# Attention: softmax denominator sums folded in two steps on GpSimd, and the head-output evacuation split into a masking step and a folding step

A Trainium2 kernel in raw Bass, reviewed for correctness before it was run.

## The reference

~~~python
import numpy as np
import jax
import jax.numpy as jnp
def _softmax(x, axis=-1):
    return jax.nn.softmax(x, axis=axis)
def _gelu(x):
    return jax.nn.gelu(x, approximate=True)
def _silu(x):
    return jax.nn.silu(x)
def _sigmoid(x):
    return jax.nn.sigmoid(x)
def _layernorm(x, axis=-1, eps=1e-05):
    m = jnp.mean(x, axis=axis, keepdims=True)
    v = jnp.var(x, axis=axis, keepdims=True)
    return (x - m) / jnp.sqrt(v + eps)
def _scatter_add(tgt, idx, src, axis=0):
    return tgt.at[idx].add(src)
def _segment_sum(src, seg, n):
    return jax.ops.segment_sum(src, seg, n)
kernel_name = 'mk_perceiver_d1_seqx_r4_1b18ce'
def setup_inputs(seed: int=0):
    np.random.seed(seed)
    _w = jnp.asarray
    def _rec_inputs():
        import jax
        import jax.numpy as jnp
        _rk = jax.random.key(seed)
        x = -0.0002928 + 1 * jax.random.normal(jax.random.fold_in(_rk, 1), (16, 64, 256), jnp.float32)
        _lenS = 64 - jax.random.randint(jax.random.fold_in(_rk, 7), (16,), 0, max(1, 64 // 4) + 1, jnp.int32)
        _lenS2 = 1601 - jax.random.randint(jax.random.fold_in(_rk, 8), (16,), 0, max(1, 1601 // 4) + 1, jnp.int32)
        _ctx_1024P = jax.random.normal(jax.random.fold_in(_rk, 11), (16, 16, 256), jnp.float32)
        _ctx_1024c = jax.random.dirichlet(jax.random.fold_in(_rk, 511), 0.3 * jnp.ones((16,), jnp.float32), (16, 1601))
        _ctx_1024t = jnp.einsum('bsk,bkd->bsd', _ctx_1024c, _ctx_1024P)
        _ctx_1024t = _ctx_1024t * jax.lax.rsqrt(jnp.mean(jnp.square(_ctx_1024t)) + 1e-12) * 0.953939
        ctx_1024 = -1.39393e-06 + 0.999914 * (_ctx_1024t + 0.3 * jax.random.normal(jax.random.fold_in(_rk, 611), (16, 1601, 256), jnp.float32))
        return (x, ctx_1024)
    x, ctx_1024 = _rec_inputs()
    def _L0_xattn_setup():
        import jax, jax.numpy as jnp
        import numpy as np
        import math
        D_MODEL = 256
        N_HEADS = 16
        D_HEAD = D_MODEL // N_HEADS
        key = jax.random.key(seed)
        ks = jax.random.split(key, 11)
        N, L, S = (2, 512, 512)
        inp = {'queries': jax.random.normal(ks[0], (N, L, D_MODEL), dtype=jnp.float32), 'keys': jax.random.normal(ks[1], (N, S, D_MODEL), dtype=jnp.float32), 'values': jax.random.normal(ks[2], (N, S, D_MODEL), dtype=jnp.float32), 'Wq': jax.random.normal(ks[3], (D_MODEL, N_HEADS * D_HEAD), dtype=jnp.float32) / math.sqrt(D_MODEL), 'bq': jnp.zeros((N_HEADS * D_HEAD,), dtype=jnp.float32), 'Wk': jax.random.normal(ks[4], (D_MODEL, N_HEADS * D_HEAD), dtype=jnp.float32) / math.sqrt(D_MODEL), 'bk': jnp.zeros((N_HEADS * D_HEAD,), dtype=jnp.float32), 'Wv': jax.random.normal(ks[5], (D_MODEL, N_HEADS * D_HEAD), dtype=jnp.float32) / math.sqrt(D_MODEL), 'bv': jnp.zeros((N_HEADS * D_HEAD,), dtype=jnp.float32), 'Wo': jax.random.normal(ks[6], (N_HEADS * D_HEAD, D_MODEL), dtype=jnp.float32) / math.sqrt(N_HEADS * D_HEAD), 'bo': jnp.zeros((D_MODEL,), dtype=jnp.float32)}
        return inp
    _L0_xattn_all = _L0_xattn_setup()
    _L0_xattn_in = {k: v for k, v in _L0_xattn_all.items() if k in ('Wq', 'bq', 'Wk', 'bk', 'Wv', 'bv', 'Wo', 'bo')}
    del _L0_xattn_all
    def _L0_attn_setup():
        import jax, jax.numpy as jnp
        import numpy as np
        DIM = 256
        D_STATE = 64
        D_CONV = 4
        EXPAND = 2
        D_INNER = DIM * EXPAND
        N_HEADS = D_INNER // 64
        HEAD_DIM = D_INNER // N_HEADS
        B_SZ = 1
        SEQ = 256
        D_IN_PROJ = 2 * D_INNER + 2 * D_STATE + N_HEADS
        EPS = 1e-06
        key = jax.random.key(seed)
        ks = jax.random.split(key, 9)
        x = jax.random.normal(ks[0], (B_SZ, SEQ, DIM), jnp.float32)
        W_in = jax.random.normal(ks[1], (D_IN_PROJ, DIM), jnp.float32) / np.sqrt(DIM)
        W_conv = jax.random.normal(ks[2], (D_INNER, 1, D_CONV), jnp.float32) / np.sqrt(D_CONV)
        b_conv = 0.01 * jax.random.normal(ks[3], (D_INNER,), jnp.float32)
        A_log = jnp.log(jnp.arange(1, D_STATE + 1, dtype=jnp.float32)) * jnp.ones((N_HEADS, HEAD_DIM, D_STATE), jnp.float32)
        D = jnp.ones((N_HEADS, HEAD_DIM), jnp.float32) + 0.01 * jax.random.normal(ks[4], (N_HEADS, HEAD_DIM), jnp.float32)
        dt_bias = 0.1 * jax.random.normal(ks[5], (N_HEADS,), jnp.float32)
        norm_w = jnp.ones((D_INNER,), jnp.float32) + 0.01 * jax.random.normal(ks[6], (D_INNER,), jnp.float32)
        W_out = jax.random.normal(ks[7], (DIM, D_INNER), jnp.float32) / np.sqrt(D_INNER)
        return {'x': x, 'W_in': W_in, 'W_conv': W_conv, 'b_conv': b_conv, 'A_log': A_log, 'D': D, 'dt_bias': dt_bias, 'norm_w': norm_w, 'W_out': W_out}
    _L0_attn_all = _L0_attn_setup()
    _L0_attn_in = {k: v for k, v in _L0_attn_all.items() if k in ('W_in', 'W_conv', 'b_conv', 'A_log', 'D', 'dt_bias', 'norm_w', 'W_out')}
    del _L0_attn_all
    def _L0_ffn_setup():
        import jax, jax.numpy as jnp
        import numpy as np
        D = 256
        E = 12
        HS = 2 * D
        HR = 3 * D
        TAU = 1.5
        def _geglu(h):
            a, g = jnp.split(h, 2, axis=-1)
            return a * jax.nn.gelu(g, approximate=False)
        key = jax.random.key(seed)
        ks = jax.random.split(key, 12)
        def xavier(k, shape):
            fan_in, fan_out = (shape[-2], shape[-1])
            lim = jnp.sqrt(6.0 / (fan_in + fan_out))
            return jax.random.uniform(k, shape, jnp.float32, -lim, lim)
        x = jax.random.normal(ks[0], (2, 256, D), jnp.float32)
        Ws1 = xavier(ks[1], (D, 2 * HS))
        bs1 = jnp.zeros((2 * HS,), jnp.float32)
        Ws2 = xavier(ks[2], (HS, D))
        bs2 = jnp.zeros((D,), jnp.float32)
        We1 = xavier(ks[3], (E, D, 2 * HR))
        be1 = jnp.zeros((E, 2 * HR), jnp.float32)
        We2 = xavier(ks[4], (E, HR, D))
        be2 = jnp.zeros((E, D), jnp.float32)
        Wr = xavier(ks[5], (D, E))
        br = jnp.zeros((E,), jnp.float32)
        return {'x': x, 'Ws1': Ws1, 'bs1': bs1, 'Ws2': Ws2, 'bs2': bs2, 'We1': We1, 'be1': be1, 'We2': We2, 'be2': be2, 'Wr': Wr, 'br': br}
    _L0_ffn_all = _L0_ffn_setup()
    _L0_ffn_in = {k: v for k, v in _L0_ffn_all.items() if k in ('Ws1', 'bs1', 'Ws2', 'bs2', 'We1', 'be1', 'We2', 'be2', 'Wr', 'br')}
    del _L0_ffn_all
    return {'x': x, 'ctx_1024': ctx_1024, 'L0_xattn_Wq': _L0_xattn_in['Wq'], 'L0_xattn_bq': _L0_xattn_in['bq'], 'L0_xattn_Wk': _L0_xattn_in['Wk'], 'L0_xattn_bk': _L0_xattn_in['bk'], 'L0_xattn_Wv': _L0_xattn_in['Wv'], 'L0_xattn_bv': _L0_xattn_in['bv'], 'L0_xattn_Wo': _L0_xattn_in['Wo'], 'L0_xattn_bo': _L0_xattn_in['bo'], 'L0_attn_W_in': _L0_attn_in['W_in'], 'L0_attn_W_conv': _L0_attn_in['W_conv'], 'L0_attn_b_conv': _L0_attn_in['b_conv'], 'L0_attn_A_log': _L0_attn_in['A_log'], 'L0_attn_D': _L0_attn_in['D'], 'L0_attn_dt_bias': _L0_attn_in['dt_bias'], 'L0_attn_norm_w': _L0_attn_in['norm_w'], 'L0_attn_W_out': _L0_attn_in['W_out'], 'L0_ffn_Ws1': _L0_ffn_in['Ws1'], 'L0_ffn_bs1': _L0_ffn_in['bs1'], 'L0_ffn_Ws2': _L0_ffn_in['Ws2'], 'L0_ffn_bs2': _L0_ffn_in['bs2'], 'L0_ffn_We1': _L0_ffn_in['We1'], 'L0_ffn_be1': _L0_ffn_in['be1'], 'L0_ffn_We2': _L0_ffn_in['We2'], 'L0_ffn_be2': _L0_ffn_in['be2'], 'L0_ffn_Wr': _L0_ffn_in['Wr'], 'L0_ffn_br': _L0_ffn_in['br']}
def reference(x, ctx_1024, L0_xattn_Wq, L0_xattn_bq, L0_xattn_Wk, L0_xattn_bk, L0_xattn_Wv, L0_xattn_bv, L0_xattn_Wo, L0_xattn_bo, L0_attn_W_in, L0_attn_W_conv, L0_attn_b_conv, L0_attn_A_log, L0_attn_D, L0_attn_dt_bias, L0_attn_norm_w, L0_attn_W_out, L0_ffn_Ws1, L0_ffn_bs1, L0_ffn_Ws2, L0_ffn_bs2, L0_ffn_We1, L0_ffn_be1, L0_ffn_We2, L0_ffn_be2, L0_ffn_Wr, L0_ffn_br):
    import jax
    import jax.numpy as jnp
    def _L0_xattn_ref(queries, keys, values, Wq, bq, Wk, bk, Wv, bv, Wo, bo):
        import jax, jax.numpy as jnp
        import numpy as np
        import math
        D_MODEL = 256
        N_HEADS = 16
        D_HEAD = D_MODEL // N_HEADS
        N, L, _ = queries.shape
        S = keys.shape[1]
        H, D = (N_HEADS, D_HEAD)
        q = (queries @ Wq + bq).reshape(N, L, H, D)
        k = (keys @ Wk + bk).reshape(N, S, H, D)
        v = (values @ Wv + bv).reshape(N, S, H, D)
        sm = jnp.einsum('nlhd,nshd->nlhs', q, k) / math.sqrt(D)
        sm = jax.nn.softmax(sm, axis=1)
        attn = jnp.einsum('nlhs,nshd->nlhd', sm, v).reshape(N, L, H * D)
        return attn @ Wo + bo
    def _L0_attn_ref(x, W_in, W_conv, b_conv, A_log, D, dt_bias, norm_w, W_out):
        import jax, jax.numpy as jnp
        import numpy as np
        DIM = 256
        D_STATE = 64
        D_CONV = 4
        EXPAND = 2
        D_INNER = DIM * EXPAND
        N_HEADS = D_INNER // 64
        HEAD_DIM = D_INNER // N_HEADS
        B_SZ = 1
        SEQ = 256
        D_IN_PROJ = 2 * D_INNER + 2 * D_STATE + N_HEADS
        EPS = 1e-06
        Bsz, L, _ = x.shape
        zxBCdt = x @ W_in.T
        z, xin, Bm, Cm, dt = jnp.split(zxBCdt, [D_INNER, 2 * D_INNER, 2 * D_INNER + D_STATE, 2 * D_INNER + 2 * D_STATE], axis=-1)
        xc = jnp.transpose(xin, (0, 2, 1))
        xc = jax.lax.conv_general_dilated(xc, W_conv, window_strides=(1,), padding=[(D_CONV - 1, 0)], feature_group_count=D_INNER, dimension_numbers=('NCH', 'OIH', 'NCH'))
        xc = xc + b_conv[None, :, None]
        xin = jax.nn.silu(jnp.transpose(xc, (0, 2, 1)))
        xh = xin.reshape(Bsz, L, N_HEADS, HEAD_DIM)
        A = -jnp.exp(A_log)
        dt = jax.nn.softplus(dt + dt_bias)
        def step(h_state, ins):
            x_t, dt_t, B_t, C_t = ins
            a = jnp.exp(dt_t[:, :, None, None] * A[None])
            h_state = a * h_state + B_t[:, None, None, :] * x_t[..., None]
            y_t = jnp.einsum('bhdn,bn->bhd', h_state, C_t)
            return (h_state, y_t)
        h0 = jnp.zeros((Bsz, N_HEADS, HEAD_DIM, D_STATE), x.dtype)
        xs = (jnp.moveaxis(xh, 1, 0), jnp.moveaxis(dt, 1, 0), jnp.moveaxis(Bm, 1, 0), jnp.moveaxis(Cm, 1, 0))
        _, ys = jax.lax.scan(step, h0, xs)
        y = jnp.moveaxis(ys, 0, 1)
        y = y + xh * D[None, None]
        y = y.reshape(Bsz, L, D_INNER)
        y = y * jax.nn.silu(z)
        rms = jnp.sqrt(jnp.mean(y * y, axis=-1, keepdims=True) + EPS)
        y = y / rms * norm_w
        return y @ W_out.T
    def _L0_ffn_ref(x, Ws1, bs1, Ws2, bs2, We1, be1, We2, be2, Wr, br):
        import jax, jax.numpy as jnp
        import numpy as np
        D = 256
        E = 12
        HS = 2 * D
        HR = 3 * D
        TAU = 1.5
        def _geglu(h):
            a, g = jnp.split(h, 2, axis=-1)
            return a * jax.nn.gelu(g, approximate=False)
        B, T, Dm = x.shape
        xf = x.reshape(-1, Dm)
        ys = _geglu(xf @ Ws1 + bs1) @ Ws2 + bs2
        logits = (xf @ Wr + br) / TAU
        top_val, top_idx = jax.lax.top_k(logits, 2)
        top_w = jax.nn.softmax(top_val, axis=-1)
        onehot = jax.nn.one_hot(top_idx, E, dtype=x.dtype)
        w = jnp.einsum('nke,nk->ne', onehot, top_w)
        h = jnp.einsum('nd,edh->enh', xf, We1) + be1[:, None, :]
        act = _geglu(h)
        yE = jnp.einsum('enh,ehd->end', act, We2) + be2[:, None, :]
        yr = jnp.einsum('end,ne->nd', yE, w)
        return (ys + yr).reshape(B, T, Dm)
    x = x + _L0_xattn_ref(_layernorm(x, axis=-1), ctx_1024, ctx_1024, L0_xattn_Wq, L0_xattn_bq, L0_xattn_Wk, L0_xattn_bk, L0_xattn_Wv, L0_xattn_bv, L0_xattn_Wo, L0_xattn_bo)
    x = x + _L0_attn_ref(_layernorm(x, axis=-1), L0_attn_W_in, L0_attn_W_conv, L0_attn_b_conv, L0_attn_A_log, L0_attn_D, L0_attn_dt_bias, L0_attn_norm_w, L0_attn_W_out)
    x = x + _L0_ffn_ref(_layernorm(x, axis=-1), L0_ffn_Ws1, L0_ffn_bs1, L0_ffn_Ws2, L0_ffn_bs2, L0_ffn_We1, L0_ffn_be1, L0_ffn_We2, L0_ffn_be2, L0_ffn_Wr, L0_ffn_br)
    return x
_drawn_inputs = setup_inputs
def setup_inputs(seed=0):
    import zlib
    import numpy as np
    out = dict(_drawn_inputs(seed))
    spreads = {'L0_xattn_bq': (0.0, 2.0),
     'L0_xattn_bk': (0.0, 0.1),
     'L0_xattn_bv': (0.0, 0.1),
     'L0_xattn_bo': (0.0, 0.8),
     'L0_ffn_bs1': (0.0, 0.8),
     'L0_ffn_bs2': (0.0, 2.0),
     'L0_ffn_be1': (0.0, 0.8),
     'L0_ffn_be2': (0.0, 2.0),
     'L0_ffn_br': (0.0, 0.8)}
    factors = {'L0_attn_b_conv': 8.0,
     'L0_attn_D': 8.0,
     'L0_attn_dt_bias': 8.0,
     'L0_attn_norm_w': 8.0,
     'L0_ffn_Ws1': 3.128,
     'L0_ffn_Ws2': 3.169,
     'L0_ffn_We1': 5.673,
     'L0_ffn_We2': 5.657,
     'L0_ffn_Wr': 5.595}
    for name, (base, spread) in spreads.items():
        noise = np.random.default_rng([zlib.crc32(name.encode()), seed]).standard_normal(out[name].shape)
        drawn = base * np.exp(spread * noise) if base else spread * noise
        out[name] = jnp.asarray(drawn.astype(out[name].dtype))
    for name, factor in factors.items():
        out[name] = (out[name] * factor).astype(out[name].dtype)
    return out
~~~

## The kernel before

This version passed the check below.

Parts that the change does not touch are left out, as marked.

~~~python
from contextlib import ExitStack
import numpy as np
import concourse.bass as bass
from concourse import mybir
F32 = mybir.dt.float32
F32R = mybir.dt.float32r
BF16 = mybir.dt.bfloat16
U32 = mybir.dt.uint32
ALU = mybir.AluOpType
ACT = mybir.ActivationFunctionType
AX_X = mybir.AxisListType.X
P = 128
NB, L, D = 16, 64, 256
TOK = NB * L
TT = TOK // P
KD = D // P
LN_EPS = 1e-5
S = 1601
H, DH = 16, 16
ROWS = [P] * (S // P) + [S % P]
NT = len(ROWS)
HC = P // DH
HQ = 4
KCH = [(i * 267, min(267, S - i * 267)) for i in range(6)]
NK = KD * len(KCH)
SLOTS = 5
SLOT = [k for _ in range(4) for k in range(4)] + [k for _ in range(2) for k in range(5)]
SUM_LAG = 2
LAG = 3
DI, NS, NH, HD = 512, 64, 8, 64
XC = DI // P
UNITS = P // 2
RMS_EPS = 1e-6
FAR = 2.0 ** 100
A_MIN = 1e-25
E, HR, HS = 12, 768, 512
TAU = 1.5
RTILES = (2 * TOK + E * (P - 1)) // P
BUFS = 3
# ... lines 40 to 51 left out
def load_inputs(nc, d, sb):
    with ExitStack() as ctx:
        loaded = ctx.enter_context(nc.semaphore("l_loaded"))
        made = ctx.enter_context(nc.semaphore("l_made"))
        chain = ctx.enter_context(nc.semaphore("l_chain"))
# ... lines 57 to 75 left out
        def _(dve):
            dve.wait_ge(made, 7)
            for i in range(HQ):
                for c in range(KD):
                    ins = nc.vector.tensor_reduce(sb["qmask"][:, c * HQ + i:c * HQ + i + 1], sb["hmask"][:, i::HQ],
                                                  AX_X, ALU.add)
            ins.then_inc(chain, 1)
def layer_norm(nc, sb, tag, xln=None):
    with ExitStack() as ctx:
        stats = ctx.enter_context(nc.sbuf_tensor(f"{tag}_stats", [P, TT, 6], F32))
        mv = ctx.enter_context(nc.sbuf_tensor(f"{tag}_mv", [P, TT, 2], F32))
        vare = ctx.enter_context(nc.sbuf_tensor(f"{tag}_vare", [P, TT], F32))
        rstd = ctx.enter_context(nc.sbuf_tensor(f"{tag}_rstd", [P, TT], F32))
        if xln is None:
            xln = ctx.enter_context(nc.sbuf_tensor(f"{tag}_xln", [P, TT, D], F32))
        ps = ctx.enter_context(nc.psum_tensor(f"{tag}_ps", [P, 4, 512], F32))
        chain = ctx.enter_context(nc.semaphore(f"{tag}_chain"))
        var_ready = ctx.enter_context(nc.semaphore(f"{tag}_var_ready"))
        rstd_ready = ctx.enter_context(nc.semaphore(f"{tag}_rstd_ready"))
        xln_ready = ctx.enter_context(nc.semaphore(f"{tag}_xln_ready"))
        turned = ctx.enter_context(nc.semaphore(f"{tag}_turned"))
        copied = ctx.enter_context(nc.semaphore(f"{tag}_copied"))
        block = ctx.enter_context(nc.Block())
        @block.vector
        def _(dve):
# ... lines 101 to 106 left out
            c.wait()
            nc.vector.tensor_scalar(vare[:, :], mv[:, :, 1], LN_EPS, None, ALU.add).then_inc(var_ready, 1)
            dve.wait_ge(rstd_ready, 1)
            for t in range(TT):
                nc.vector.tensor_scalar(xln[:, t, :], sb["x"][:, t, :], mv[:, t, 0:1], rstd[:, t:t + 1],
                                        ALU.subtract, ALU.mult).then_inc(xln_ready, 1)
        @block.gpsimd
        def _(pool):
# ... lines 115 to 144 left out
SSM_LOADS = 14
# ... lines 146 to 161 left out
def query_projection(nc, d, sb, a, m, ssm_loaded, slots_cleared):
    with ExitStack() as ctx:
        wq = ctx.enter_context(nc.sbuf_tensor("wq", [P, KD, D], F32))
        bq = ctx.enter_context(nc.sbuf_tensor("bq", [P, KD], F32))
        q = ctx.enter_context(nc.sbuf_tensor("q", [P, KD, TOK], F32))
        bqs = ctx.enter_context(nc.sbuf_tensor("bqs", [P, KD], F32))
        ps = ctx.enter_context(nc.psum_tensor("q_ps", [P, 4, 512], F32))
        loaded = ctx.enter_context(nc.semaphore("q_loaded"))
        rest = ctx.enter_context(nc.semaphore("q_rest"))
        scaled = ctx.enter_context(nc.semaphore("q_scaled"))
        done = ctx.enter_context(nc.semaphore("q_done"))
        high = ctx.enter_context(nc.semaphore("q_high"))
        made = ctx.enter_context(nc.semaphore("q_made"))
# ... lines 175 to 179 left out
        def _(sp):
# ... lines 181 to 188 left out
            sp.dma_start(d["x_slots"].rearrange("(t p) d -> p t d", p=P),
                         sb["zeros"][:, :].unsqueeze(1).broadcast_to([P, RTILES, D])).then_inc(slots_cleared, 16)
            sp.wait_ge(rest, 96)
        @block.tensor
# ... lines 193 to 219 left out
                part = a["qTh"][:, m, n * 512:(n + 1) * 512].bitcast(F32)
                nc.vector.tensor_tensor(a["qTl"][:, m, n * 512:(n + 1) * 512], q[:, m, n * 512:(n + 1) * 512],
                                        part, ALU.subtract)
def attention(nc, d, sb, a):
    with ExitStack() as ctx:
        def sbuf(name, shape, dt=F32):
            return ctx.enter_context(nc.sbuf_tensor(name, shape, dt))
        def sem(name):
            return ctx.enter_context(nc.semaphore(name))
        ctxT = [sbuf(f"ctxT{b}", [P, KD, S]) for b in range(2)]
        kT = [[sbuf(f"kT{b}{part}", [P, KD, S], F32R) for part in "hl"] for b in range(2)]
        qbd = [[sbuf(f"qbd{b}{part}", [P, KD, HC, L], F32R) for part in "hl"] for b in range(2)]
        prob = sbuf("prob", [P, SLOTS, H, L])
        mx = sbuf("mx", [P, SLOTS, H])
        vb = sbuf("vb", [P, SLOTS, D])
        half = sbuf("half", [P, 2, H, L // 2])
        z = sbuf("z", [P, 2, H])
        rz = sbuf("rz", [P, 2, H])
        vn = sbuf("vn", [P, SLOTS, D])
        otmp = sbuf("otmp", [P, KD, HQ, L])
        ps_s = [ctx.enter_context(nc.psum_tensor(f"ps_s{i}", [P, 2, 512], F32)) for i in range(2)]
        ps_v = ctx.enter_context(nc.psum_tensor("ps_v", [P, 512], F32))
        ps_k = [ctx.enter_context(nc.psum_tensor(f"ps_k{i}", [P, 512], F32)) for i in range(2)]
        ps_o = ctx.enter_context(nc.psum_tensor("ps_o", [P, 512], F32))
        ctx_loaded = [sem("ctx_loaded0"), sem("ctx_loaded1")]
        qbd_ready = sem("qbd_ready")
        k_product = sem("k_product")
        kh_ready = sem("kh_ready")
        kT_ready = sem("kT_ready")
        v_product = sem("v_product")
        vb_ready = sem("vb_ready")
        scores_ready = sem("scores_ready")
        max_ready = sem("max_ready")
        sub_ready = sem("sub_ready")
        exp_ready = sem("exp_ready")
        half_ready = sem("half_ready")
        z_ready = sem("z_ready")
        rz_ready = sem("rz_ready")
        vn_ready = sem("vn_ready")
        pv_done = sem("pv_done")
        o_ready = sem("o_ready")
        o_half = sem("o_half")
        o_read = sem("o_read")
        block = ctx.enter_context(nc.Block())
        def pairs(eng, batch, tail=None):
            for par in range(2):
                batch(par, par)
            with eng.Fori(1, NB // 2 - 1) as it:
                for par in range(2):
                    batch(it * 2 + par, par)
            for par in range(2):
                batch(NB - 2 + par, par)
            if tail:
                tail()
        def is_first(n):
            return isinstance(n, int) and n == 0
        def is_last(n):
            return isinstance(n, int) and n == NB - 1
        def before(t, par, back):
            i = (NT * par + t - back) % (2 * NT)
            return ROWS[i % NT], SLOT[i], i % 2
        @block.sync
        def _(sp):
            def batch(n, par):
                if not (isinstance(n, int) and n < 2):
                    sp.wait_ge(v_product, (n - 1) * NT)
                sp.dma_start(ctxT[par][:, :, :], d["ctxT"][n].rearrange("(c p) s -> p c s", p=P))\
# ... lines 287 to 289 left out
        def _(pool):
            def spread_part(n, par, j):
                c, part = j // 2, j % 2
                src = (a["qTh"], a["qTl"])[part]
                pool.tensor_tensor(
                    qbd[par][part][:, c, :, :],
                    src[:, c, bass.ds(n * L, L)].bitcast(F32).unsqueeze(1).broadcast_to([P, HC, L]),
                    sb["hmask"][:, :].unsqueeze(2).broadcast_to([P, HC, L]), ALU.mult).then_inc(qbd_ready, 1)
            def scale_values(g, par, t):
                rows, slot, i = before(t, par, SUM_LAG)
                pool.wait_ge(rz_ready, g + 1)
                pool.wait_ge(vb_ready, g + 1)
                if not (isinstance(g, int) and g < 4):
                    pool.wait_ge(pv_done, g - 3)
                pool.tensor_tensor(vn[0:rows, slot, :].rearrange("p (h e) -> p h e", h=H),
                                   vb[0:rows, slot, :].rearrange("p (h e) -> p h e", h=H),
                                   rz[0:rows, i, :].unsqueeze(2).broadcast_to([rows, H, DH]), ALU.mult)\
                    .then_inc(vn_ready, 1)
            def batch(n, par):
                if is_first(n):
                    for j in range(2 * KD):
                        spread_part(0, 0, j)
                for t in range(NT):
                    g = n * NT + t
                    rows, slot, i = before(t, par, 0)
                    if not (isinstance(g, int) and g < SUM_LAG):
                        scale_values(g - SUM_LAG, par, t)
                    pool.wait_ge(exp_ready, g + 1)
                    if not (isinstance(g, int) and g < 2):
                        pool.wait_ge(z_ready, g - 1)
                    pool.tensor_tensor(half[0:rows, i, :, :], prob[0:rows, slot, :, 0:L // 2],
                                       prob[0:rows, slot, :, L // 2:L], ALU.add).then_inc(half_ready, 1)
                    if t in (5, 7, 9, 11) and not is_last(n):
                        spread_part(n + 1, 1 - par, (t - 5) // 2)
            def tail():
                for k in range(SUM_LAG):
                    scale_values(NB * NT - SUM_LAG + k, 0, k)
            pairs(pool, batch, tail)
        @block.scalar
        def _(act):
            def keys(n, par, j):
                m, (s0, w) = j % KD, KCH[j // KD]
                act.wait_ge(k_product, n * NK + j + 1)
                nc.scalar.activation(kT[par][0][:, m, s0:s0 + w], ps_k[j % 2][:, 0:w], ACT.Identity,
                                     bias=a["bk"][:, m:m + 1]).then_inc(kh_ready, 1)
            def batch(n, par):
                if is_first(n):
                    for j in range(NK):
                        keys(0, 0, j)
                for t in range(NT):
                    g = n * NT + t
                    rows, slot, _ = before(t, par, 0)
                    if t < NK and not is_last(n):
                        keys(n + 1, 1 - par, t)
                    act.wait_ge(sub_ready, g + 1)
                    nc.scalar.activation(prob[0:rows, slot, :, :], prob[0:rows, slot, :, :], ACT.Exp)\
                        .then_inc(exp_ready, 1)
            pairs(act, batch)
        @block.tensor
        def _(pe):
            def keys(n, par, j):
                m, (s0, w) = j % KD, KCH[j // KD]
                if j == 0:
                    pe.wait_ge(ctx_loaded[par], (n - par) * 8 + 16)
                if not (is_first(n) and j < 2):
                    pe.wait_ge(kT_ready, n * NK + j - 1)
                for k in range(KD):
                    ins = nc.tensor.matmul(ps_k[j % 2][:, 0:w], a["wk"][:, k, m * P:(m + 1) * P],
                                           ctxT[par][:, k, s0:s0 + w], start=(k == 0), stop=(k == KD - 1))
                ins.then_inc(k_product, 1)
            def values_product(g, n, par, t, back):
                rows, slot, i = before(t, par, back)
                tile = (NT * par + t - back) % NT
                pe.wait_ge(vn_ready, g + 1)
                if tile == 0 and not is_first(n):
                    pe.wait_ge(o_read, n)
                for q in range(H // HQ):
                    j, c = q % 2, q // 2
                    ins = nc.tensor.matmul(ps_o[64 * j:64 * j + 64, c * HQ * L:(c + 1) * HQ * L],
                                           vn[0:rows, slot, HQ * DH * q:HQ * DH * (q + 1)],
                                           prob[0:rows, slot, HQ * q:HQ * (q + 1), :].rearrange("p h l -> p (h l)"),
                                           start=(tile == 0 and c == 0), stop=(tile == NT - 1),
                                           skip_group_check=True)
                ins.then_inc(pv_done, 1)
            def batch(n, par):
                if is_first(n):
                    for j in range(NK):
                        keys(0, 0, j)
                for t in range(NT):
                    g = n * NT + t
                    rows, slot, i = before(t, par, 0)
                    s0 = t * P
                    if not (isinstance(g, int) and g < 1):
                        pe.wait_ge(vb_ready, g)
                    for k in range(KD):
# ... lines 385 to 387 left out
                    if t == 0:
                        pe.wait_ge(kT_ready, n * NK + NK)
                        pe.wait_ge(qbd_ready, (n + 1) * 2 * KD)
                    if not (isinstance(g, int) and g < 2):
                        pe.wait_ge(sub_ready, g - 1)
                    for c in range(KD):
                        for kp, qp in ((0, 0), (0, 1), (1, 0)):
                            ins = nc.tensor.matmul(ps_s[i][0:rows, c, :], kT[par][kp][:, c, s0:s0 + rows],
                                                   qbd[par][qp][:, c, :, :].rearrange("p h l -> p (h l)"),
                                                   start=(kp == qp), stop=(kp == 1))
                    ins.then_inc(scores_ready, 1)
                    if t < NK and not is_last(n):
                        keys(n + 1, 1 - par, t)
                    if not (isinstance(g, int) and g < LAG):
                        values_product(g - LAG, n - 1 if t < LAG else n, par, t, LAG)
            def tail():
                for k in range(LAG):
                    values_product(NB * NT - LAG + k, NB - 1, 0, k, LAG)
            pairs(pe, batch, tail)
        @block.vector
        def _(dve):
            def sum_tile(g, par, t):
                rows, slot, i = before(t, par, SUM_LAG)
                dve.wait_ge(half_ready, g + 1)
                if not (isinstance(g, int) and g < 2):
                    dve.wait_ge(rz_ready, g - 1)
                nc.vector.tensor_reduce(z[0:rows, i, :], half[0:rows, i, :, :], AX_X, ALU.add).then_inc(z_ready, 1)
            def invert_tile(g, par, t):
                rows, slot, i = before(t, par, SUM_LAG)
                dve.wait_ge(z_ready, g + 1)
                if not (isinstance(g, int) and g < 2):
                    dve.wait_ge(vn_ready, g - 1)
                nc.vector.reciprocal(rz[0:rows, i, :], z[0:rows, i, :]).then_inc(rz_ready, 1)
            def take_output(n):
                o = ps_o[:, :].rearrange("p (c i l) -> p (c i) l", c=KD, i=HQ)
                dve.wait_ge(pv_done, n * NT + NT)
                if not is_first(n):
                    dve.wait_ge(o_read, n)
                nc.vector.tensor_tensor(
                    otmp[:, :, :, :].rearrange("p c i l -> p (c i) l"), o,
                    sb["qmask"][:, :].unsqueeze(2).broadcast_to([P, KD * HQ, L]), ALU.mult).then_inc(o_half, 1)
                dve.wait_ge(o_half, n + 1)
                nc.vector.tensor_reduce(a["oT"][:, :, bass.ds(n * L, L)],
                                        otmp[:, :, :, :].rearrange("p c i l -> p c l i"), AX_X, ALU.add)\
                    .then_inc(o_read, 1)
            def low_keys(n, par, j):
                m, (s0, w) = j % KD, KCH[j // KD]
                dve.wait_ge(kh_ready, n * NK + j + 1)
                nc.vector.scalar_tensor_tensor(out=kT[par][1][:, m, s0:s0 + w], in0=ps_k[j % 2][:, 0:w],
                                               scalar=a["bk"][:, m:m + 1],
                                               in1=kT[par][0][:, m, s0:s0 + w].bitcast(F32),
                                               op0=ALU.add, op1=ALU.subtract).then_inc(kT_ready, 1)
            def batch(n, par):
                if is_first(n):
                    for j in range(NK):
                        low_keys(0, 0, j)
                for t in range(NT):
                    g = n * NT + t
                    rows, slot, i = before(t, par, 0)
                    early = isinstance(g, int) and g < 4
                    summed = not (isinstance(g, int) and g < SUM_LAG)
                    if summed:
                        sum_tile(g - SUM_LAG, par, t)
                    dve.wait_ge(v_product, g + 1)
                    if not early:
                        dve.wait_ge(vn_ready, g - 3)
                    nc.vector.tensor_tensor(vb[0:rows, slot, :], ps_v[0:rows, 0:D], a["bv"][0:rows, :], ALU.add)\
                        .then_inc(vb_ready, 1)
                    if summed:
                        invert_tile(g - SUM_LAG, par, t)
                    scores = ps_s[i][0:rows, :, :].rearrange("p c (h l) -> p (c h) l", h=HC)
                    dve.wait_ge(scores_ready, g + 1)
                    nc.vector.tensor_reduce(mx[0:rows, slot, :], scores, AX_X, ALU.max).then_inc(max_ready, 1)
                    dve.wait_ge(max_ready, g + 1)
                    if not early:
                        dve.wait_ge(pv_done, g - 3)
                    nc.vector.tensor_tensor(prob[0:rows, slot, :, :], scores,
                                            mx[0:rows, slot, :].unsqueeze(2).broadcast_to([rows, H, L]),
                                            ALU.subtract).then_inc(sub_ready, 1)
                    if t < NK and not is_last(n):
                        low_keys(n + 1, 1 - par, t)
                    if t == LAG - 1 and not is_first(n):
                        take_output(n - 1)
            def tail():
                for k in range(SUM_LAG):
                    g = NB * NT - SUM_LAG + k
                    sum_tile(g, 0, k)
                    invert_tile(g, 0, k)
                take_output(NB - 1)
            pairs(dve, batch, tail)
def output_projection(nc, sb, a):
    with ExitStack() as ctx:
        ps = ctx.enter_context(nc.psum_tensor("op_ps", [P, TT, 512], F32))
        biased = ctx.enter_context(nc.semaphore("op_biased"))
        done = ctx.enter_context(nc.semaphore("op_done"))
        block = ctx.enter_context(nc.Block())
        @block.tensor
        def _(pe):
            for t in range(TT):
                for c in range(KD):
                    ins = nc.tensor.matmul(ps[:, t, 0:D], a["oT"][:, c, t * P:(t + 1) * P], a["wo"][:, c, :],
                                           start=(c == 0), stop=(c == KD - 1))
                ins.then_inc(done, 1)
        @block.vector
        def _(dve):
            for t in range(TT):
                nc.vector.tensor_tensor(sb["x"][:, t, :], sb["x"][:, t, :], a["bo"][:, :], ALU.add).then_inc(biased, 1)
            for t in range(TT):
                dve.wait_ge(done, t + 1)
                dve.wait_ge(biased, t + 1)
                nc.vector.tensor_tensor(sb["x"][:, t, :], sb["x"][:, t, :], ps[:, t, 0:D], ALU.add)
def ssm_projections(nc, sb, m, loaded):
    with ExitStack() as ctx:
        def sbuf(name, shape, dt=F32):
            return ctx.enter_context(nc.sbuf_tensor(name, shape, dt))
        def sem(name):
            return ctx.enter_context(nc.semaphore(name))
        conv = sbuf("conv", [P, 2, NB, L])
        dt_v = sbuf("dt_v", [NH, NB, L])
        dt_a = sbuf("dt_a", [NH, NB, L])
        part = [sbuf(f"part{i}", [P, 2, TOK], BF16) for i in range(3)]
        left = sbuf("left", [P, 2, TOK])
        ps = [ctx.enter_context(nc.psum_tensor(f"sp_ps{i}", [P, 2, 512], F32)) for i in range(4)]
        product = sem("sp_product")
        bc_ready = sem("sp_bc_ready")
        z_ready = sem("sp_z_ready")
        a_exp = sem("sp_a_exp")
        conv_bias = sem("sp_conv_bias")
# ... lines 516 to 527 left out
        def out_of(eng, j):
# ... lines 529 to 535 left out
            else:
                eng.wait_ge(z_ready, c + 1)
        def banks(j, rows=P):
            return ps[j % 4][0:rows, :, :].rearrange("p a s -> p (a s)")
# ... lines 540 to 574 left out
        def _(act):
# ... lines 576 to 621 left out
            for j, (kind, c) in enumerate(jobs):
                if kind == "z":
                    act.wait_ge(product, j + 1)
                    nc.scalar.activation(m["yg"][:, c, :], banks(j), ACT.Silu).then_inc(z_ready, 1)
        @block.vector
        def _(dve):
            cc = Chain(dve, conv_chain)
            def convolve(c):
                dve.wait_ge(conv_bias, c + 1)
                x4 = banks(c + 1).rearrange("p (b l) -> p b l", b=NB)
                for k in range(1, 4):
                    out = conv[:, c % 2, :, k:L]
                    ins = nc.vector.scalar_tensor_tensor(out=out, in0=x4[:, :, 0:L - k],
                                                         scalar=m["convw"][:, c, 3 - k:4 - k], in1=out,
                                                         op0=ALU.mult, op1=ALU.add)
                    if k < 3:
                        cc.link(ins)
# ... lines 639 to 652 left out
            dve.wait_ge(a_exp, 1)
            nc.vector.tensor_scalar(m["A"][:, :], m["A"][:, :], -1.0, -A_MIN, ALU.mult, ALU.min)
            dve.wait_ge(dt_act, 4)
            nc.vector.scalar_tensor_tensor(out=dt_a[:, :, :], in0=dt_v[:, :, :], scalar=0.0, in1=dt_a[:, :, :],
                                           op0=ALU.max, op1=ALU.add).then_inc(dt_ready, 1)
            dve.wait_ge(dt_ready, 1)
            nc.vector.memset(dt_a[:, :, 0:1], FAR).then_inc(dt_ready, 1)
# ... lines 660 to 675 left out
def state_space(nc, sb, m):
    with ExitStack() as ctx:
        def sbuf(name, shape, dt=F32):
            return ctx.enter_context(nc.sbuf_tensor(name, shape, dt))
        def sem(name):
            return ctx.enter_context(nc.semaphore(name))
        DECAYS, INPS, STATES, SEEN = 2, 4, 4, 4
# ... lines 683 to 686 left out
        ps_dt = ctx.enter_context(nc.psum_tensor("ps_dt", [P, 2, 512], F32))
        ps_x = [ctx.enter_context(nc.psum_tensor(f"ps_x{i}", [P, 2, 512], F32)) for i in range(2)]
        ps_y = ctx.enter_context(nc.psum_tensor("ps_y", [P, 2, 512], F32))
# ... lines 690 to 700 left out
        FOLD_LAG = 4
# ... lines 702 to 709 left out
        def has(c, k, back):
            return k >= back or not isinstance(c, int)
        @block.tensor
        def _(pe):
            def fold(c, k, g):
                q, j = order[k]
                pe.wait_ge(seen_ready, g + 1)
                if k == 0 and not isinstance(c, int):
                    pe.wait_ge(y_skip, c)
                for n in range(2):
# ... lines 720 to 761 left out
        def _(dve):
            def scan(c, k, g):
                dve.wait_ge(inp_ready, g + 1)
                dve.wait_ge(decay_ready, g + 1)
                if k >= STATES or not isinstance(c, int):
                    dve.wait_ge(seen_ready, g - STATES + 1)
                nc.vector.tensor_tensor_scan(state[:, k % STATES, :], decay[:, k % DECAYS, :], inp[:, k % INPS, :],
                                             0.0, ALU.mult, ALU.add).then_inc(state_ready, 1)
            def take_output(c):
                dve.wait_ge(folded, c * UNITS + UNITS)
                x = m["xs"][:, bass.ds(c, 1), :].rearrange("p a s -> p (a s)")
                nc.vector.scalar_tensor_tensor(out=x, in0=x, scalar=m["dskip"][:, bass.ds(c, 1)], in1=flat(ps_y),
                                               op0=ALU.mult, op1=ALU.add).then_inc(y_skip, 1)
            def gate_output(c):
                dve.wait_ge(y_skip, c + 1)
                x = m["xs"][:, bass.ds(c, 1), :].rearrange("p a s -> p (a s)")
                y = m["yg"][:, bass.ds(c, 1), :].rearrange("p a s -> p (a s)")
                nc.vector.tensor_tensor(y, x, y, ALU.mult).then_inc(y_out, 1)
            def chunk(c):
                for k in range(UNITS):
                    g = c * UNITS + k
                    dve.wait_ge(xb_ready, g + 1)
                    if has(c, k, INPS):
                        dve.wait_ge(state_ready, g - INPS + 1)
                    nc.vector.tensor_tensor(inp[:, k % INPS, :], flat(ps_x[k % 2]), m["BT"][:, :], ALU.mult)\
                        .then_inc(inp_ready, 1)
                    if has(c, k, 1):
                        scan(c, (k - 1) % UNITS, g - 1)
                    if not isinstance(c, int):
                        if k == FOLD_LAG - 1:
                            take_output(c - 1)
# ... lines 793 to 800 left out
        def _(pool):
            def chunk(c):
                for k in range(UNITS):
                    g = c * UNITS + k
                    pool.wait_ge(state_ready, g + 1)
                    if has(c, k, SEEN):
                        pool.wait_ge(folded, g - SEEN + 1)
                    pool.tensor_tensor(seen[:, k % SEEN, :], state[:, k % STATES, :], m["CT"][:, :], ALU.mult)\
                        .then_inc(seen_ready, 1)
            chunks(pool, chunk)
def ssm_output(nc, d, sb, m, f):
    with ExitStack() as ctx:
        ms = ctx.enter_context(nc.sbuf_tensor("so_ms", [P, TT], F32))
        rr = ctx.enter_context(nc.sbuf_tensor("so_rr", [P, TT], F32))
        ps_m = ctx.enter_context(nc.psum_tensor("so_ps_m", [P, 512], F32))
        ps = ctx.enter_context(nc.psum_tensor("so_ps", [P, 4, 512], F32))
        squared = ctx.enter_context(nc.semaphore("so_squared"))
        scaled = ctx.enter_context(nc.semaphore("so_scaled"))
        summed = ctx.enter_context(nc.semaphore("so_summed"))
        mean_ready = ctx.enter_context(nc.semaphore("so_mean_ready"))
        rr_ready = ctx.enter_context(nc.semaphore("so_rr_ready"))
        product = ctx.enter_context(nc.semaphore("so_product"))
        added = ctx.enter_context(nc.semaphore("so_added"))
        f["bias"] = ctx.enter_context(nc.sbuf_tensor("bias", [96, 2 * HR + D], F32))
        f["rounded"] = ctx.enter_context(nc.sbuf_tensor("rounded", [96, 2 * HR + D], BF16))
        cleared = ctx.enter_context(nc.semaphore("so_cleared"))
        made = ctx.enter_context(nc.semaphore("so_made"))
        left_ready = ctx.enter_context(nc.semaphore("so_left_ready"))
        part_ready = ctx.enter_context(nc.semaphore("so_part_ready"))
# ... lines 830 to 855 left out
        def _(dve):
            for c in range(XC):
                nc.vector.tensor_scalar(m["w_out"][:, c, :], m["w_out"][:, c, :], m["nw"][:, c:c + 1], None, ALU.mult)\
                    .then_inc(scaled, 1)
            dve.wait_ge(summed, 1)
            nc.vector.tensor_scalar(ms[:, :], ps_m[:, 0:TT], 1.0 / DI, RMS_EPS, ALU.mult, ALU.add)\
                .then_inc(mean_ready, 1)
            dve.wait_ge(rr_ready, 1)
            for t in range(TT):
                dve.wait_ge(product, t + 1)
                nc.vector.scalar_tensor_tensor(out=sb["x"][:, t, :], in0=ps[:, t % 4, 0:D], scalar=rr[:, t:t + 1],
                                               in1=sb["x"][:, t, :], op0=ALU.mult, op1=ALU.add).then_inc(added, 1)
        @block.gpsimd
        def _(pool):
# ... lines 870 to 889 left out
def build_routing(pool, f, made):
    def iota(out, pattern, mult=0):
        return pool.iota(out, pattern=pattern, base=0, channel_multiplier=mult, allow_small_or_imprecise_dtypes=True)
    c = Chain(pool, made)
    c.link(iota(f["experts"][:, :], [[1, E]]))
# ... lines 895 to 925 left out
def experts(nc, d, sb, f):
    with ExitStack() as ctx:
        def sbuf(name, shape, dt=F32):
            return ctx.enter_context(nc.sbuf_tensor(name, shape, dt))
        def sem(name):
            return ctx.enter_context(nc.semaphore(name))
# ... lines 932 to 947 left out
        slot_f = sbuf("slot_f", [P, TT, 2])
        slot = sbuf("slot", [P, TT * 2], U32)
        passed = sbuf("passed", [P, RTILES, E])
        owner = sbuf("owner", [P, RTILES])
# ... lines 952 to 964 left out
        ps_a = [ctx.enter_context(nc.psum_tensor(f"e_ps_a{i}", [P, 512], F32)) for i in range(2)]
        ps_g = [ctx.enter_context(nc.psum_tensor(f"e_ps_g{i}", [P, 512], F32)) for i in range(2)]
        ps_h = [ctx.enter_context(nc.psum_tensor(f"e_ps_h{i}", [P, 512], F32)) for i in range(2)]
        ps_y = ctx.enter_context(nc.psum_tensor("e_ps_y", [P, 512], F32))
        ps_x = ctx.enter_context(nc.psum_tensor("e_ps_x", [P, 512], F32))
# ... lines 970 to 999 left out
        def known(v, below):
            return isinstance(v, int) and v < below
        def behind(kind, T, turn, b, half, back):
            if half >= back:
# ... lines 1004 to 1010 left out
        def _(sp):
# ... lines 1012 to 1015 left out
            def one(kind, T, turn, b):
                if not (isinstance(turn, int) and turn == RTILES // BUFS - 1):
                    load_x(T + BUFS, turn + 1, b)
                sp.wait_ge(y_taken, T + 1)
# ... lines 1020 to 1029 left out
        def _(pool):
            pool.wait_ge(f["slots_cleared"], 16)
            pool.wait_ge(slot_ready, 1)
            for t in range(TT):
                for i in range(2):
                    j = 2 * t + i
                    pool.indirect_dma_start(d["x_slots"][:, :],
                                            bass.IndirectOffsetOnAxis(ap=slot[:, j:j + 1], axis=0),
                                            f["xln"][:, t, :], None).then_inc(scattered, 16)
            pool.wait_ge(owner_ready, 1)
# ... lines 1040 to 1048 left out
            for t in range(TT):
                for i in range(2):
                    j = 2 * t + i
                    pool.indirect_dma_start(back[:, t, i, :], None, d["y_slots"][:, :],
                                            bass.IndirectOffsetOnAxis(ap=slot[:, j:j + 1], axis=0))\
                        .then_inc(y_back[t], 16)
        @block.tensor
        def _(pe):
# ... lines 1057 to 1113 left out
            def one(kind, T, turn, b):
                for half in range(2):
                    up(kind, T, turn, b, half)
                    if half == 0:
                        if kind == "routed" and not (isinstance(T, int) and T == TT + RTILES - 1):
                            turn_x(T + 1, (turn if b < BUFS - 1 else turn + 1), (b + 1) % BUFS)
                        elif kind == "shared" and T == TT - 1:
# ... lines 1121 to 1127 left out
            def count():
# ... lines 1129 to 1132 left out
                for t in range(TT):
                    ins = nc.tensor.matmul(
                        ps_r[:, (t + 1) * E:].rearrange("p (t e) -> p t e", e=E), f["all"][:, :],
                        f["taken"][:, t:t + 1, :].broadcast_to([P, TT - t, E]), start=False, stop=(t == TT - 1),
                        skip_group_check=True)
                ins.then_inc(rank_ready, 1)
# ... lines 1139 to 1180 left out
        def _(dve):
# ... lines 1182 to 1224 left out
            def assign_rows():
# ... lines 1226 to 1232 left out
                c.link(nc.vector.tensor_reduce(slot_f[:, :, :].rearrange("p t i -> p (t i)"),
                                               placed[:, :, :, :].rearrange("p t i e -> p (t i) e"), AX_X, ALU.add))
                nc.vector.tensor_copy(slot[:, :], slot_f[:, :, :].rearrange("p t i -> p (t i)")).then_inc(slot_ready, 1)
            def multiply(kind, T, turn, b, half):
                w, q = width(kind), T * 2 + half
# ... lines 1238 to 1284 left out
def perceiver_layer(nc, d):
    with ExitStack() as ctx:
        def sbuf(name, shape, dt=F32, to=ctx):
            return to.enter_context(nc.sbuf_tensor(name, shape, dt))
# ... lines 1289 to 1291 left out
        slots_cleared = ctx.enter_context(nc.semaphore("slots_cleared"))
        load_inputs(nc, d, sb)
        layer_norm(nc, sb, "ln1")
        f = {n: ctx.enter_context(nc.semaphore(n)) for n in ("wr_loaded", "bias_loaded", "ws_loaded")}
# ... lines 1296 to 1301 left out
        with ExitStack() as ssm:
            ssm_loaded = ssm.enter_context(nc.semaphore("ssm_loaded"))
# ... lines 1304 to 1328 left out
def kernel(**inputs):
# ... lines 1330 to 1356 left out
    for name, v in lay.items():
        v = _np.ascontiguousarray(v)
        arrays[f"in_{name}_dram"] = v
        d[name] = nc.dram_tensor(f"in_{name}_dram", v.shape, _mybir.dt.from_np(v.dtype), kind="ExternalInput").ap()
    d["out"] = nc.dram_tensor("out_0_dram", (TOK, D), _mybir.dt.float32, kind="ExternalOutput").ap()
    for name in ("x_slots", "y_slots"):
        d[name] = nc.dram_tensor(name, (RTILES * P, D), _mybir.dt.float32, kind="Internal").ap()
# ... lines 1364 to 1367 left out
~~~

## The change

The softmax denominator is now shortened twice on GpSimd: 64 columns are added down to 32 in `half`, then to 16 in the new double-buffered `quarter`. The VectorE `tensor_reduce` therefore reads a quarter of the row instead of half. The evacuation of `ps_o` is split into `take_output`, which masks into `otmp`, and `fold_output`, which runs one tile later. TensorE may overwrite `ps_o` as soon as the masking is done (`o_masked`), without waiting for the fold.

~~~diff
--- before.py
+++ after.py
@@ -231,9 +231,10 @@
         qbd = [[sbuf(f"qbd{b}{part}", [P, KD, HC, L], F32R) for part in "hl"] for b in range(2)]
         prob = sbuf("prob", [P, SLOTS, H, L])
         mx = sbuf("mx", [P, SLOTS, H])
         vb = sbuf("vb", [P, SLOTS, D])
-        half = sbuf("half", [P, 2, H, L // 2])
+        half = sbuf("half", [P, H, L // 2])
+        quarter = sbuf("quarter", [P, 2, H, L // 4])
         z = sbuf("z", [P, 2, H])
         rz = sbuf("rz", [P, 2, H])
         vn = sbuf("vn", [P, SLOTS, D])
         otmp = sbuf("otmp", [P, KD, HQ, L])
@@ -252,14 +253,15 @@
         max_ready = sem("max_ready")
         sub_ready = sem("sub_ready")
         exp_ready = sem("exp_ready")
         half_ready = sem("half_ready")
+        quarter_ready = sem("quarter_ready")
         z_ready = sem("z_ready")
         rz_ready = sem("rz_ready")
         vn_ready = sem("vn_ready")
         pv_done = sem("pv_done")
         o_ready = sem("o_ready")
-        o_half = sem("o_half")
+        o_masked = sem("o_masked")
         o_read = sem("o_read")
         block = ctx.enter_context(nc.Block())
         def pairs(eng, batch, tail=None):
             for par in range(2):
@@ -314,12 +316,17 @@
                     rows, slot, i = before(t, par, 0)
                     if not (isinstance(g, int) and g < SUM_LAG):
                         scale_values(g - SUM_LAG, par, t)
                     pool.wait_ge(exp_ready, g + 1)
+                    if not (isinstance(g, int) and g < 1):
+                        pool.wait_ge(quarter_ready, g)
+                    pool.tensor_tensor(half[0:rows, :, :], prob[0:rows, slot, :, 0:L // 2],
+                                       prob[0:rows, slot, :, L // 2:L], ALU.add).then_inc(half_ready, 1)
+                    pool.wait_ge(half_ready, g + 1)
                     if not (isinstance(g, int) and g < 2):
                         pool.wait_ge(z_ready, g - 1)
-                    pool.tensor_tensor(half[0:rows, i, :, :], prob[0:rows, slot, :, 0:L // 2],
-                                       prob[0:rows, slot, :, L // 2:L], ALU.add).then_inc(half_ready, 1)
+                    pool.tensor_tensor(quarter[0:rows, i, :, :], half[0:rows, :, 0:L // 4],
+                                       half[0:rows, :, L // 4:L // 2], ALU.add).then_inc(quarter_ready, 1)
                     if t in (5, 7, 9, 11) and not is_last(n):
                         spread_part(n + 1, 1 - par, (t - 5) // 2)
             def tail():
                 for k in range(SUM_LAG):
@@ -361,9 +368,9 @@
                 rows, slot, i = before(t, par, back)
                 tile = (NT * par + t - back) % NT
                 pe.wait_ge(vn_ready, g + 1)
                 if tile == 0 and not is_first(n):
-                    pe.wait_ge(o_read, n)
+                    pe.wait_ge(o_masked, n)
                 for q in range(H // HQ):
                     j, c = q % 2, q // 2
                     ins = nc.tensor.matmul(ps_o[64 * j:64 * j + 64, c * HQ * L:(c + 1) * HQ * L],
                                            vn[0:rows, slot, HQ * DH * q:HQ * DH * (q + 1)],
@@ -407,12 +414,13 @@
         @block.vector
         def _(dve):
             def sum_tile(g, par, t):
                 rows, slot, i = before(t, par, SUM_LAG)
-                dve.wait_ge(half_ready, g + 1)
+                dve.wait_ge(quarter_ready, g + 1)
                 if not (isinstance(g, int) and g < 2):
                     dve.wait_ge(rz_ready, g - 1)
-                nc.vector.tensor_reduce(z[0:rows, i, :], half[0:rows, i, :, :], AX_X, ALU.add).then_inc(z_ready, 1)
+                nc.vector.tensor_reduce(z[0:rows, i, :], quarter[0:rows, i, :, :], AX_X, ALU.add)\
+                    .then_inc(z_ready, 1)
             def invert_tile(g, par, t):
                 rows, slot, i = before(t, par, SUM_LAG)
                 dve.wait_ge(z_ready, g + 1)
                 if not (isinstance(g, int) and g < 2):
@@ -424,10 +432,11 @@
                 if not is_first(n):
                     dve.wait_ge(o_read, n)
                 nc.vector.tensor_tensor(
                     otmp[:, :, :, :].rearrange("p c i l -> p (c i) l"), o,
-                    sb["qmask"][:, :].unsqueeze(2).broadcast_to([P, KD * HQ, L]), ALU.mult).then_inc(o_half, 1)
-                dve.wait_ge(o_half, n + 1)
+                    sb["qmask"][:, :].unsqueeze(2).broadcast_to([P, KD * HQ, L]), ALU.mult).then_inc(o_masked, 1)
+            def fold_output(n):
+                dve.wait_ge(o_masked, n + 1)
                 nc.vector.tensor_reduce(a["oT"][:, :, bass.ds(n * L, L)],
                                         otmp[:, :, :, :].rearrange("p c i l -> p c l i"), AX_X, ALU.add)\
                     .then_inc(o_read, 1)
             def low_keys(n, par, j):
@@ -467,14 +476,17 @@
                     if t < NK and not is_last(n):
                         low_keys(n + 1, 1 - par, t)
                     if t == LAG - 1 and not is_first(n):
                         take_output(n - 1)
+                    if t == LAG and not is_first(n):
+                        fold_output(n - 1)
             def tail():
                 for k in range(SUM_LAG):
                     g = NB * NT - SUM_LAG + k
                     sum_tile(g, 0, k)
                     invert_tile(g, 0, k)
                 take_output(NB - 1)
+                fold_output(NB - 1)
             pairs(dve, batch, tail)
 def output_projection(nc, sb, a):
     with ExitStack() as ctx:
         ps = ctx.enter_context(nc.psum_tensor("op_ps", [P, TT, 512], F32))
~~~

## The check

The check is the build for the chip, then a run in the instruction-level simulator with its race detector on. The run must end, and the outputs must be finite and agree with the reference within bounds. The ways it can end:

A. it passes
B. a data race: two accesses to the same memory (SBUF, PSUM or DRAM) that nothing orders, a PSUM bank conflict among them
C. a semaphore race: a wait that different increments can meet, or an increment or clear that is not ordered with a wait and can change what the wait sees
D. deadlock or hang: instructions wait on each other for ever, whether the build finds the cycle, the simulator stops, or the run times out
E. NaN or inf turns up in an output or on the way
F. wrong values: finite, but they differ from the reference by more than the check allows
G. a read of memory that was never written or still holds another tile's data, or an access out of bounds
H. the build refuses the kernel: no space, an operand or instruction that the hardware rules do not allow, or a check of the builder such as low-precision accumulation
I. the chip stops the program with an error

## The review, before the run

Notation: `NT` = 13, `NB` = 16, g = n*13 + t, 208 tiles in all.

**`half`, now single-buffered.** GpSimd is both its only writer and its only reader.
- Write to read: the second add stands behind `pool.wait_ge(half_ready, g + 1)`. The first add has incremented exactly g+1 times by then. This wait is needed on one engine, and it is present.
- Read to next write: tile g's first add stands behind `pool.wait_ge(quarter_ready, g)`, which is met only when tile g-1's second add is complete. The guard skips only g = 0.
- The 65-row tile writes and reads the same `0:rows`, so nothing unwritten is read.

**`quarter[i]`, two buffers.** GpSimd writes it and VectorE reads it in `sum_tile`.
- Write to read: `dve.wait_ge(quarter_ready, g + 1)`.
- Reuse: tile g waits `z_ready >= g - 1`, so the reduce of tile g-2 is complete. That tile used the same buffer.
- Parity: `before` takes i modulo 26 and then modulo 2. 26 is even and `n*13 + t` has the parity of `13*par + t`, so the index stays consistent across the `Fori` trips. `SUM_LAG` = 2 keeps the parity.

**`prob` slots.** VectorE no longer waits on `half_ready`, so the ordering of GpSimd's read against the next write needs another route. `quarter_ready` at tile g implies the first add of g is complete. The subtract at tile g also waits `pv_done >= g - 3`, which follows from `vn_ready`, `rz_ready`, `z_ready` and `quarter_ready` of tile g-4. The slot reuse distance is 4 or 5, also across the 26-tile wrap.

**`ps_o`.** This place deserves the least trust, because TensorE's release moved from `o_read` to `o_masked`.
- The only reader of `ps_o` is the multiply in `take_output`, and that instruction itself carries `.then_inc(o_masked, 1)`.
- For batch n, tile 0, reached at t = 3, TensorE waits `o_masked >= n`. The n-th increment is `take_output(n-1)`, which has waited `pv_done >= n*13`.
- No bank conflict is left. The fold touches only SBUF.
- TensorE's other PSUM writes keep their own waits: `sub_ready` for `ps_s`, `vb_ready` for `ps_v` and `kT_ready` for `ps_k`. None leaned on the old `o_read`.

**`otmp`.** `take_output(n)` waits `o_read >= n`, so fold n-1 is complete. `fold_output(n)` waits `o_masked >= n + 1`. Folds run at t = 3 of batches 1 to 15, and the tail adds the sixteenth. `oT` is complete before the block ends.

**Deadlock.**
- GpSimd's new waits are on its own earlier instructions. Its `z_ready >= g - 1` is already implied by `rz_ready` in the preceding `scale_values(g-2)`.
- VectorE at tile g needs GpSimd's tile g-2, which needs exp of g-2 and inverses up to g-4. The inverses, and the subtract that feeds this exp, come earlier in VectorE's program.
- At t = 2 VectorE waits `pv_done >= n*13`. TensorE supplies this in its own t = 2, before its `o_masked` wait at t = 3.
- The tail sums tile 206 after 207 `quarter` adds and tile 207 after all 208.

**Semaphores.** `half_ready` and `quarter_ready` are raised only by GpSimd, and `o_masked` only by VectorE. Each increment is separated from the next by a wait that includes it. The dynamic expression `g` in a wait already appears as `pe.wait_ge(vb_ready, g)`.

**Space.** The old `half` took 2·16·32·4 = 4096 bytes per partition. The new pair takes 2048 + 2048. One more semaphore is small against the 256 on the core (the Trainium skill's "Trainium Kernel Development and Optimization" page), of which some are reserved.

**Operands and numerics.** GpSimd touches only SBUF. Each lane reads its own partitions, and the slices `0:16` and `16:32` match the output's `[rows, 16, 16]`. The reduce yields `[rows, 16]`. This is fp32 addition in another order, so the differences are at rounding level.

Chances: A 95%, B 1.5%, C 0.5%, D 1%, E 0.3%, F 0.7%, G 0.3%, H 0.5%, I 0.2%.

Forecast: A

## The result

The version passed the check.

## Which parts matter

Each of these was run through the same check:

- the change without its part at lines 318 to 321 (from `if not (isinstance(g, int) and g < 2):`) of the kernel before: was refused by the build ("IndexError: too many indices for AP: access pattern is 3-dimensional, but 4 were indexed /   line 291, in attention: @block.gpsimd /   line 329, in _: pairs(pool, batch, tail)")
- the change without its part at lines 365 to 414 (from `pe.wait_ge(o_read, n)`) of the kernel before: was refused by the build ("IndexError: too many indices for AP: access pattern is 3-dimensional, but 4 were indexed /   line 488, in _: pairs(dve, batch, tail) /   line 268, in pairs: batch(par, par)")

## Why

The version passed, and the visible lines give an ordering for each thing the change moved. 16 batches of 13 tiles give 208 tiles, with g = n*13 + t.

**`ps_o`.** This is the riskiest move, because TensorE now continues after the mask instead of after the fold. The multiply in `take_output` is the only reader of `ps_o`, and that same instruction carries `.then_inc(o_masked, 1)`. For batch n, tile 0 comes at t = 3 and stands behind `pe.wait_ge(o_masked, n)`. The n-th increment comes from `take_output(n-1)`, at t = 2 of batch n, and that has waited for `pv_done` to reach n*13. The fold reads only `otmp`, so it needs nothing from `ps_o`.

A wait for n + 1 would deadlock. In code order TensorE stands at tile 0 of batch n. The increment it would need is in `take_output(n)`, which VectorE reaches one batch later and which waits for `pv_done` at n*13 + 13. TensorE raises that only after tile 0. This was not run.

**`otmp`.** There is one buffer for two steps that now lie a tile apart. `take_output(n)` waits with `dve.wait_ge(o_read, n)` for fold n-1, and `fold_output(n)` waits with `dve.wait_ge(o_masked, n + 1)` for its mask. The call after `take_output(NB - 1)` in `tail` supplies the sixteenth fold. Without it the last batch's columns of `oT` would not be written here (not run).

**`half`, now one buffer.** GpSimd writes it and reads it. The read stands behind `pool.wait_ge(half_ready, g + 1)`, and the next write behind `pool.wait_ge(quarter_ready, g)`. Dropping either would leave two accesses on one engine that no semaphore orders (not run).

**`quarter`, two buffers.** The old `z_ready` wait at g - 1 now stands in front of the second add. It proves that the reduce of tile g-2, the last reader of the same `i`, has finished. `before` takes the index modulo 26 and then modulo 2, so the parity holds across loop trips. VectorE's read waits with `dve.wait_ge(quarter_ready, g + 1)`.

**`prob`.** VectorE's wait moved from `half_ready` to `quarter_ready`, which is stronger: the second add of a tile starts only after its first add has completed. The subtract for tile g waits for `pv_done` at g - 3. Through `vn_ready`, `rz_ready`, `z_ready` and `quarter_ready` that covers GpSimd's read in tile g-4, and no slot is used again sooner than four tiles later.

**Shapes and numbers.** The halves `0:L // 4` and `L // 4:L // 2` are 16 columns each, and the reduce covers 16. The sum holds the same 64 fp32 terms in another order. `half` and `quarter` together take the 4096 bytes per partition that the old `half` took.

**The runs with a part left out.** Both were refused by the build with "IndexError: too many indices for AP: access pattern is 3-dimensional, but 4 were indexed". The first trace runs through `pairs(pool, batch, tail)` and the second through `pairs(dve, batch, tail)`. They show that the new shape of `half` must be followed on both engines.

They settle nothing about the waits. Each stopped before any simulation, so no run isolates `o_masked`, `half_ready` or `quarter_ready`. Nothing shown measures whether the change saves time.

## On a chip

No chip run is shown, so timing and numbers on the device remain open. The Trainium skill's "PSUM — Partial Sum Buffer" page says that a TensorE write colliding with a VectorE read in one bank and quadrant ends with an error status and mostly wrong data, so the `ps_o` hand-over matters there too. That the hand-over is ordered rests on the code, where the increment is attached to the reading multiply itself.

## The review in hindsight

The forecast of a pass was right. The deciding step was to ask who still reads `ps_o` after the release moved: "The only reader of `ps_o` is the multiply in `take_output`, and that instruction itself carries `.then_inc(o_masked, 1)`." It then counted the n-th increment against TensorE's tile 0 at t = 3 and placed both sides in code order, which closed the race and the deadlock at this hand-over together.

It also followed the indirect order for `prob` once VectorE's direct wait on `half_ready` was gone.

One statement is loose: "The slot reuse distance is 4 or 5, also across the 26-tile wrap." Slot 4 appears only at indices 20 and 25 of `SLOT`, so from 25 to its next use there are 21 tiles. The claim should have been "at least 4", which is all the `pv_done` wait needs. The conclusion is unaffected.

## What to carry to other kernels

When a release moves to an earlier step, list every later instruction that still reads the buffer, and check that the count the writer waits for cannot be reached before every one of those reads, on every engine, is complete. When a helper is split in two, check that the scratch buffer between the halves is guarded in both directions and that the tail calls both halves. When a buffer loses its double-buffer axis, change every index on every engine: here the build refused both half-done versions that were run, by the rank of the access. Such a refusal says nothing about whether the waits are right.
